# A change to a kernel

A Trainium2 kernel in Tile for eight cores. Each change is traced through the code before it is run; then its result is given, and at the end why.

## The inputs

From the reference program:

~~~python
kernel_name = 'mk_vit_tower_d1_tok_img768_r4_a41bc5'
~~~

The reference program's inputs, by name, type and shape, before any split over the cores:

~~~text
x: bfloat16 [16, 3, 96, 96]
L0_tok_conv_w: bfloat16 [192, 3, 16, 16]
L0_tok_conv_b: bfloat16 [192]
L0_tok_pos_table: bfloat16 [1024, 192]
L0_attn_w_in: bfloat16 [576, 192]
L0_attn_w_out: bfloat16 [192, 192]
L0_ffn_Wg: bfloat16 [128, 192]
L0_ffn_e_bias: bfloat16 [128]
L0_ffn_W_gate_up: bfloat16 [128, 192, 928]
L0_ffn_W_down: bfloat16 [128, 464, 192]
L0_ffn_Wsg: bfloat16 [192, 928]
L0_ffn_Wsu: bfloat16 [192, 928]
L0_ffn_Wsd: bfloat16 [928, 192]
~~~

## The kernel

This version passes the check below. Parts that the changes do not touch are left out, as marked.

~~~python
import contextlib
import numpy as np
import ml_dtypes
import concourse.bass as bass
from concourse import mybir
F32 = mybir.dt.float32
BF = mybir.dt.bfloat16
HF = mybir.dt.float16
I16 = mybir.dt.int16
I32 = mybir.dt.int32
ALU = mybir.AluOpType
ACT = mybir.ActivationFunctionType
AX = mybir.AxisListType
ALL8 = ("core_a", "core_b", "hbm")
NT = 6
CH = 96
T = 72
TP = 80
def input_shard_spec():
    return {"x": (ALL8, None, None, None)}
def _consts():
    bf = ml_dtypes.bfloat16
# ... lines 23 to 37 left out
    cb[81, 488:560] = 1.0
    jt = np.zeros((8, 128, NT), np.float32)
    for p in range(8):
        jt[p] = (p + 1 + 8 * np.arange(NT))[None, :]
    return ca.astype(bf), cb.astype(bf), jt
def kernel(tc, ins, outs):
# ... lines 44 to 48 left out
    V, S, P, G, Q = nc.vector, nc.scalar, nc.tensor, nc.gpsimd, nc.sync
    with contextlib.ExitStack() as es:
        sb = es.enter_context(tc.sbuf_pool(name="sb", bufs=1))
        ev1 = sb.tile([1, 8, 4], F32, name="ev1")
        ev2 = sb.tile([1, 8], F32, name="ev2")
        ev3 = sb.tile([1, 8, 8], F32, name="ev3")
        ev4 = sb.tile([1, 8], F32, name="ev4")
        ev5 = sb.tile([1, 8], F32, name="ev5")
        ev6 = sb.tile([96, 8, 12], F32, name="ev6")
        ev7 = sb.tile([96, 8, 4], F32, name="ev7")
        x2all = sb.tile([128, 5, 192], BF, name="x2all")
        wpall = sb.tile([128, 8, 82], BF, name="wpall")
        wwall = sb.tile([128, 8, 80], BF, name="wwall")
        rcv = sb.tile([TP, 8, 192], BF, name="rcv")
        fin = sb.tile([36, 8, 2, 192], BF, name="fin")
        x = ins["x"]
        ptab = ins["L0_tok_pos_table"]
        wgu_d, wd_d = ins["L0_ffn_W_gate_up"], ins["L0_ffn_W_down"]
        xs = sb.tile([96, 12, 96], BF, name="xs")
        def load_x(eng, b, c, sft):
            eng.dma_start(out=xs[32 * c + sft:32 * c + 32:2, 6 * b:6 * b + 6, 0:96 - 8 * sft],
                          in_=x[b, c].rearrange("(f k) w -> k f w", k=16)[:, :, 8 * sft:96])
        posA = sb.tile([82, 192], BF, name="posA")
        posB = sb.tile([81, 192], BF, name="posB")
        def load_pos(eng, k):
            src = ptab[k * 512:k * 512 + 480, :].rearrange("(l r) c -> l r c", r=160)[:, 0:27, :]
            eng.dma_start(out=(posB if k else posA)[0:81, :], in_=src)
        man = tc.manual_schedule(engines={mybir.EngineType.PE, mybir.EngineType.Activation, mybir.EngineType.DVE, mybir.EngineType.Pool})
        man.__enter__()
        dum = sb.tile([1, 4], F32, name="dum")
        V.memset(dum[:], 0.0)
        wz = sb.tile([128, 512], BF, name="wz")
        V.memset(wz[:], 0.0)
        cw = sb.tile([96, 2, 768], BF, name="cw")
        ca = sb.tile([128, 128], BF, name="ca")
        cb = sb.tile([128, 632], BF, name="cb")
        win = sb.tile([96, 6, 192], BF, name="win")
        wout = sb.tile([96, 2, 192], BF, name="wout")
        Q.dma_start(out=cw[:], in_=ins["L0_tok_conv_w"].rearrange("(t p) c k q -> p t (c k q)", p=96))
        S.dma_start(out=ca[:], in_=ca_d[:, :])
        load_x(G, 0, 0, 0)
        load_x(S, 0, 1, 0)
        S.activation(out=dum[0:1, 2:3], in_=dum[0:1, 3:4], func=ACT.Sqrt)
        Q.dma_start(out=win[:], in_=ins["L0_attn_w_in"].rearrange("(p t) c -> p t c", t=6))
        load_x(G, 0, 0, 1)
        load_x(Q, 0, 1, 1)
        load_x(G, 0, 2, 0)
        load_x(Q, 1, 1, 0)
        load_x(G, 0, 2, 1)
        load_x(Q, 1, 1, 1)
        load_x(G, 1, 0, 0)
        load_x(Q, 1, 2, 0)
        load_x(G, 1, 0, 1)
        load_x(G, 1, 2, 1)
        Q.dma_start(out=cb[:], in_=cb_d[:, :])
        load_pos(G, 0)
        load_pos(Q, 1)
        Q.dma_start(out=posA[81:82, :], in_=ins["L0_tok_conv_b"].rearrange("(o c) -> o c", o=1))
        Q.dma_start(out=wout[:], in_=ins["L0_attn_w_out"].rearrange("(p t) c -> p t c", t=2))
        wg = sb.tile([128, 192], BF, name="wg")
        Q.dma_start(out=wg[:], in_=ins["L0_ffn_Wg"][:, :])
        ebias = sb.tile([T, 128], BF, name="ebias")
        Q.dma_start(out=ebias[:], in_=ins["L0_ffn_e_bias"].rearrange("(o c) -> o c", o=1).broadcast_to([T, 128]))
        jcol = sb.tile([128, NT], F32, name="jcol")
        pid = Q.partition_id()
        Q.dma_start(out=jcol[:], in_=jt_d[bass.ds(pid, 1)].rearrange("o p j -> (o p) j"))
        wsg = sb.tile([96, 2, 928], BF, name="wsg")
        Q.dma_start(out=wsg[:], in_=ins["L0_ffn_Wsg"].rearrange("(k p) f -> p k f", k=2))
        wsu = sb.tile([96, 2, 928], BF, name="wsu")
        Q.dma_start(out=wsu[:], in_=ins["L0_ffn_Wsu"].rearrange("(k p) f -> p k f", k=2))
        wsd = sb.tile([116, 4, 384], BF, name="wsd")
        Q.dma_start(out=wsd[:], in_=ins["L0_ffn_Wsd"].rearrange("(a p b) f -> p a (b f)", a=4, b=2))
        cc = es.enter_context(tc.collective(
            replica_groups=[list(range(8))],
            shared_outs=[ev1[:], ev2[:], ev3[:], ev4[:], ev5[:], ev6[:], ev7[:], x2all[:], wpall[:], wwall[:], rcv[:], fin[:]], sems=12))
        sems = list(cc.sems)
        def xchg(k, out, in_, **kw):
            inc = cc.remote_dma_broadcast_einops(out, in_, remote_sem=sems[k], **kw)
            return lambda: cc.wait_inc(sems[k], inc, acquire=[out])
        idb = ca[:]
        tri = cb[:, 0:128]
        oneb = cb[:, 128:256]
        rind = cb[0:8, 256:384]
        slot = cb[:, 384:480]
        iotae = cb[:, 480:481]
        oha = cb[0:82, 488:560]
        ohb = cb[0:81, 560:632]
        onef = sb.tile([1, 128], F32, name="onef")
        V.memset(onef[:], 1.0 / 127.0)
        o127 = sb.tile([1, 128], F32, name="o127")
        V.memset(o127[:], 127.0)
        n1024 = sb.tile([128, 1], F32, name="n1024")
        V.memset(n1024[:], -1024.0)
        thr2 = sb.tile([128, 2], F32, name="thr2")
        V.memset(thr2[:, 0:1], 0.5)
        V.memset(thr2[:, 1:2], 96.5)
        eps5 = sb.tile([128, 1], F32, name="eps5")
        V.memset(eps5[:], 1e-5)
        vpad = sb.tile([96, 2, 2, 128], BF, name="vpad")
        V.memset(vpad[:], 0.0)
        apad = sb.tile([108, 4, 2, 64], BF, name="apad")
        V.memset(apad[:], 0.0)
        VM = sb.tile([128, 4, 384], BF, name="VM")
        V.memset(VM[:], 0.0)
        st1 = sb.tile([128, 4], F32, name="st1")
        V.memset(st1[:], 1e-8)
        st3 = sb.tile([128, 8], F32, name="st3")
        V.memset(st3[:], 3.0e38)
        x2b = sb.tile([TP, 192], BF, name="x2b")
        V.memset(x2b[:], 0.0)
        wp_ = sb.tile([128, 82], BF, name="wp_")
        V.memset(wp_[:], -1024.0)
        ww_ = sb.tile([128, 80], BF, name="ww_")
        V.memset(ww_[:], 0.0)
        oneT = sb.tile([128, T], F32, name="oneT")
        V.memset(oneT[:], 1.0)
        chs = sb.tile([T, 130], F32, name="chs")
        V.memset(chs[:], 3.0e38)
        idft = sb.tile([128, 128], F32, name="idft")
        G.tensor_copy(out=idft[:], in_=ca[:])
        idf = idft[:]
        hmt = sb.tile([96, 6], F32, name="hmt")
        G.tensor_copy(out=hmt[:], in_=cb[0:96, 481:487])
        with tc.psum_pool(name="psA", bufs=1) as ps:
            def ptile(shape, dt=F32, tag="tp", bufs=3):
                return ps.tile(shape, dt, tag=tag, bufs=bufs, name=tag)
            wps = ptile([128, 512], F32, "ht", 1)
            def heat(n, cols=256):
                for _ in range(n):
                    P.matmul(wps[:, 0:cols], lhsT=wz[:, 0:128], rhs=wz[:, 0:cols], start=True, stop=True)
            heat(7, 512)
            def colred(st, n, op, name):
                tp = ptile([n, 128], F32, "st", 2)
                P.transpose(tp[:], st, idf)
                r = sb.tile([n, 1], F32, name=name)
                V.tensor_reduce(out=r[:], in_=tp[:], op=op, axis=AX.X)
                return r
            def bcred(row, mul, f, op, name, n=8):
                o = ptile([128, n * f], F32, "st", 2)
                P.matmul(o[:], lhsT=mul[:], rhs=row, start=True, stop=True)
                g = sb.tile([128, f], F32, name=name)
                V.tensor_reduce(out=g[:], in_=o[:].rearrange("p (r f) -> p f r", r=n), op=op, axis=AX.X)
                return g
            def recip(a, n, name):
                r = sb.tile([128, n], F32, name=name)
                V.reciprocal(out=r[:], in_=a)
                return r
            cwp = sb.tile([96, 8, 2, 96], BF, name="cwp")
            cwv = cw[:].rearrange("p t (r m) -> p m t r", m=8)
            V.tensor_copy(out=cwp[:, 0:4], in_=cwv[:, 0:4])
            V.tensor_copy(out=cwp[:, 4:8], in_=cwv[:, 4:8])
            sw = sb.tile([128, 2], F32, name="sw")
            isw = sb.tile([128, 2], F32, name="isw")
            def wmax(i):
                tpw = ptile([1, 96], F32, "st", 2)
                P.transpose(tpw[:], wmx[:, i:i + 1], idf[0:96, 0:96])
                wm = sb.tile([1, 1], F32, name=f"wm{i}")
                V.tensor_reduce(out=wm[:], in_=tpw[:], op=ALU.max, axis=AX.X)
                return wm
            def wscale(i, wm):
                wb = ptile([128, 1], F32, "st", 2)
                P.matmul(wb[:], lhsT=onef[:], rhs=wm[:], start=True, stop=True)
                V.tensor_scalar(out=sw[:, i:i + 1], in0=wb[:], scalar1=1e-8 / 127.0, scalar2=None, op0=ALU.max)
                V.reciprocal(out=isw[:, i:i + 1], in_=sw[:, i:i + 1])
            wmx = sb.tile([96, 2], F32, name="wmx")
            V.tensor_reduce(out=wmx[:, 0:1], in_=win[:].rearrange("p a b -> p (a b)"), op=ALU.max, axis=AX.X, apply_absolute_value=True)
            cT = sb.tile([96, 8, 192], BF, name="cT")
            for g4 in range(2):
                tp = ptile([96, 4, 192], BF)
                for kk in range(4):
                    for t in range(2):
                        P.transpose(tp[:, kk, t * 96:t * 96 + 96], cwp[:, g4 * 4 + kk, t], idb[0:96, 0:96])
                (V.tensor_copy if g4 % 2 else S.copy)(out=cT[:, g4 * 4:g4 * 4 + 4, :], in_=tp[:])
            wraw = []
            for c in range(2):
                tp = ptile([96, 6, 96], BF)
                for t in range(6):
                    P.transpose(tp[:, t, :], win[:, t, c * 96:c * 96 + 96], idb[0:96, 0:96])
                wr = sb.tile([96, 576], BF, name=f"wraw{c}")
                S.copy(out=wr[:].rearrange("k (p t) -> k t p", t=6), in_=tp[:])
# ... lines 229 to 236 left out
            for k in range(8):
                P.matmul(hps[:], lhsT=xsf[:, k::16], rhs=cT[:, k, :], start=(k == 0), stop=False)
            P.matmul(hps[:], lhsT=ohb, rhs=posB[:], start=False, stop=False)
            P.matmul(hps[:], lhsT=oha, rhs=posA[:], start=False, stop=True)
            wq = [sb.tile([96, 576], I16, name=f"wq{c}") for c in range(2)]
            wT = [sb.tile([96, 576], HF, name=f"wT{c}") for c in range(2)]
            V.tensor_scalar(out=wq[0][:], in0=wraw[0][:], scalar1=isw[0:96, 0:1], scalar2=None, op0=ALU.mult)
            S.activation(out=wq[1][:], in_=wraw[1][:], func=ACT.Copy, scale=isw[0:96, 0:1])
            V.tensor_copy(out=wT[0][:], in_=wq[0][:])
            V.tensor_scalar(out=st1[96:128, 0:3], in0=isw[96:128, 0:1].to_broadcast([32, 3]), scalar1=1e-8, scalar2=None, op0=ALU.mult)
            h0 = sb.tile([T, 192], F32, name="h0")
            st_ln = sb.tile([T, 6], F32, name="st_ln")
            mv_ln = sb.tile([T, 2], F32, name="mv_ln")
            V.bn_stats(out=st_ln[:], in_=hps[:])
            V.bn_aggr(out=mv_ln[:], in_=st_ln[:])
            sd_ln = sb.tile([T, 1], F32, name="sd_ln")
            S.activation(out=sd_ln[:], in_=mv_ln[:, 1:2], func=ACT.Sqrt, bias=eps5[0:T, :])
            xT = sb.tile([96, 2, T], F32, name="xT")
            xh = sb.tile([96, 2, T], HF, name="xh")
            xo = sb.tile([96, 2, T], HF, name="xo")
            heat(10)
            V.tensor_copy(out=wT[1][:], in_=wq[1][:])
            rs_ln = sb.tile([T, 1], F32, name="rs_ln")
            V.reciprocal(out=rs_ln[:], in_=sd_ln[:])
            xl = sb.tile([T, 192], F32, name="xl")
# ... lines 262 to 271 left out
            woq = sb.tile([96, 2, 2, 96], I16, name="woq")
            woT = sb.tile([96, 2, 192], BF, name="woT")
# ... lines 274 to 283 left out
            for c in range(2):
                for t in range(2):
                    P.transpose(tpo[:, c, t, :], wout[:, t, c * 96:c * 96 + 96], idb[0:96, 0:96])
            S.activation(out=dum[0:1, 2:3], in_=sd_ln[0:1, 0:1], func=ACT.Exp, scale=0.0)
            wgT = sb.tile([96, 2, 128], F32, name="wgT")
            for i, dst in enumerate((qkq, qkk, qkv)):
# ... lines 290 to 294 left out
            w4 = sb.tile([128, 1], F32, name="w4")
# ... lines 296 to 302 left out
            tqs = [sb.tile([96, 2, T], I16, name=f"tq{i}") for i in range(3)]
            qm = sb.tile([96, 2, 2, 6, 36], BF, name="qm")
            tq0 = tqs[0][:].rearrange("p c (i n) -> p c i n", i=2)
            ki = sb.tile([96, 2, T], BF, name="ki")
            S.activation(out=tqs[1][:], in_=qkk[:], func=ACT.Copy, scale=f1[0:96, 1:2])
            V.tensor_scalar(out=tqs[0][:], in0=qkq[:], scalar1=f1[0:96, 0:1], scalar2=None, op0=ALU.mult)
            for h in range(3):
                V.tensor_scalar(out=qm[:, :, :, h, :], in0=tq0, scalar1=hmt[:, h:h + 1], scalar2=None, op0=ALU.mult)
            V.tensor_copy(out=ki[:], in_=tqs[1][:])
            S.activation(out=qm[:, :, :, 5, :], in_=tq0, func=ACT.Copy, scale=hmt[:, 5:6])
            for h in (3, 4):
                V.tensor_scalar(out=qm[:, :, :, h, :], in0=tq0, scalar1=hmt[:, h:h + 1], scalar2=None, op0=ALU.mult)
            S.activation(out=tqs[2][:], in_=qkv[:], func=ACT.Copy, scale=f1[0:96, 2:3])
            st2 = sb.tile([128, 1], F32, name="st2")
            V.tensor_scalar(out=st2[:], in0=f1[:, 0:1], scalar1=f1[:, 1:2], scalar2=r4[:], op0=ALU.mult, op1=ALU.mult)
# ... lines 318 to 330 left out
            rowm = sb.tile([108, 8], F32, name="rowm")
            V.tensor_reduce(out=rowm[:], in_=sp[:], op=ALU.max, axis=AX.X)
            sqk = sb.tile([128, 1], F32, name="sqk")
# ... lines 334 to 336 left out
            for c in range(2):
                for i in range(2):
                    P.matmul(vt[:, c * 2 + i, :], lhsT=vpad[:, c, i, :], rhs=idb[0:96, 0:96], start=True, stop=True)
            S.copy(out=VM[0:36, :, 0:336].rearrange("p b (i s) -> p b i s", s=112)[:, :, :, 0:16],
                   in_=vt[0:36, :, 0:48].rearrange("p b (i d) -> p b i d", d=16))
# ... lines 342 to 348 left out
            ss = sb.tile([128, 1], F32, name="ss")
            S1 = sb.tile([108, 8, 36], I16, name="S1")
            Ex = sb.tile([108, 8, 36], F32, name="Ex")
            rmx = sb.tile([108, 8], I16, name="rmx")
            H = [slice(0, 4), slice(4, 8)]
            V.tensor_scalar(out=rmx[:], in0=rowm[:], scalar1=f2[0:108, :], scalar2=None, op0=ALU.mult)
            V.tensor_scalar(out=S1[:, H[0]], in0=sp[:, H[0]], scalar1=f2[0:108, :], scalar2=None, op0=ALU.mult)
            V.tensor_scalar(out=ss[:], in0=g2[:], scalar1=sqk[:], scalar2=None, op0=ALU.mult)
            V.tensor_tensor(out=S1[:, H[0]], in0=S1[:, H[0]], in1=rmx[:, H[0]].unsqueeze(2).to_broadcast([108, 4, 36]), op=ALU.subtract)
            S.activation(out=Ex[:, H[0]], in_=S1[:, H[0]], func=ACT.Exp, scale=ss[0:108, :])
            V.tensor_scalar(out=S1[:, H[1]], in0=sp[:, H[1]], scalar1=f2[0:108, :], scalar2=None, op0=ALU.mult)
            V.tensor_tensor(out=S1[:, H[1]], in0=S1[:, H[1]], in1=rmx[:, H[1]].unsqueeze(2).to_broadcast([108, 4, 36]), op=ALU.subtract)
            S.activation(out=Ex[:, H[1]], in_=S1[:, H[1]], func=ACT.Exp, scale=ss[0:108, :])
            heat(16)
            for hf in H:
# ... lines 364 to 368 left out
            rs = sb.tile([108, 8], F32, name="rs")
            V.reciprocal(out=rs[:], in_=st3[0:108, :])
            V.tensor_tensor(out=Ex[:], in0=Ex[:], in1=rs[:].unsqueeze(2).to_broadcast([108, 8, 36]), op=ALU.mult)
            wscale(1, wm1)
            s1v = sb.tile([128, 1], F32, name="s1v")
# ... lines 374 to 380 left out
            aT = sb.tile([128, 4, 108], BF, name="aT")
            st4 = sb.tile([128, 1], F32, name="st4")
            heat(5)
            for q2 in range(2):
                V.tensor_scalar(out=apad[:, 2 * q2:2 * q2 + 2, :, 0:36], in0=Ex[:, 4 * q2:4 * q2 + 4].rearrange("p (b t) k -> p b t k", t=2),
                                scalar1=f3[0:108, :], scalar2=128.0, op0=ALU.mult, op1=ALU.add)
                for b in (2 * q2, 2 * q2 + 1):
                    P.transpose(tp[:, b, :], apad[:, b].rearrange("p t k -> p (t k)"), idb[0:108, 0:108])
            V.tensor_scalar(out=st4[:], in0=f3[:], scalar1=rv8[:], scalar2=None, op0=ALU.mult)
            V.tensor_scalar(out=aT[:], in0=tp[:], scalar1=-128.0, scalar2=None, op0=ALU.add)
# ... lines 391 to 404 left out
            sav = sb.tile([128, 1], F32, name="sav")
# ... lines 406 to 412 left out
            ct = sb.tile([96, 2, T], I16, name="ct")
            V.tensor_scalar(out=ct[:], in0=cp[:], scalar1=f4[0:96, :], scalar2=None, op0=ALU.mult)
            ci = sb.tile([96, 2, T], BF, name="ci")
            V.tensor_copy(out=ci[:], in_=ct[:])
            st5 = sb.tile([128, 1], F32, name="st5")
            V.tensor_scalar(out=st5[:], in0=f4[:], scalar1=rav[:], scalar2=None, op0=ALU.mult)
            S.activation(out=dum[0:1, 0:1], in_=f4[0:1, :], func=ACT.Sqrt)
            heat(9)
            yp = ptile([96, 2, T], F32, "mm", 2)
# ... lines 422 to 428 left out
            sco = sb.tile([128, 1], F32, name="sco")
            V.tensor_scalar(out=sco[:], in0=g4[:], scalar1=sav[:], scalar2=None, op0=ALU.mult)
            xq = sb.tile([96, 2, T], F32, name="xq")
            xqh = sb.tile([96, 2, T], I16, name="xqh")
            V.tensor_scalar(out=xqh[:], in0=xT[:], scalar1=f1[0:96, 3:4], scalar2=None, op0=ALU.mult)
            V.tensor_scalar(out=xq[:], in0=xqh[:], scalar1=g1[0:96, 3:4], scalar2=None, op0=ALU.mult)
            wgm = sb.tile([128, 6], F32, name="wgm")
            V.bn_stats(out=wgm[:], in_=wg[:])
            wgv = sb.tile([128, 2], F32, name="wgv")
            V.bn_aggr(out=wgv[:], in_=wgm[:])
            wgc = sb.tile([128, 192], F32, name="wgc")
# ... lines 440 to 444 left out
            sy = sb.tile([128, 1], F32, name="sy")
            r = sb.tile([96, 2, T], F32, name="r")
            yq = sb.tile([96, 2, T], I16, name="yq")
# ... lines 448 to 455 left out
            st6 = sb.tile([96, 12], F32, name="st6")
# ... lines 457 to 459 left out
            st7 = sb.tile([96, 4], F32, name="st7")
# ... lines 461 to 464 left out
            mv = sb.tile([96, 2, 2], F32, name="mv")
            for c in range(2):
                V.bn_aggr(out=mv[:, c, :], in_=ev6[:, :, 6 * c:6 * c + 6])
            rs6 = sb.tile([96, 2], F32, name="rs6")
            sd6 = sb.tile([96, 2], F32, name="sd6")
            S.activation(out=sd6[:], in_=mv[:, :, 1], func=ACT.Sqrt, bias=eps5[0:96, :])
            w7()
            gx = sb.tile([96, 2], F32, name="gx")
            V.tensor_reduce(out=gx[:], in_=ev7[:, :, 0:2].rearrange("p r f -> p f r"), op=ALU.max, axis=AX.X)
            gn = sb.tile([96, 2], F32, name="gn")
# ... lines 475 to 477 left out
            V.tensor_tensor(out=gx[:], in0=gx[:], in1=gn[:], op=ALU.max)
            V.reciprocal(out=rs6[:], in_=sd6[:])
            gs = sb.tile([96, 2], F32, name="gs")
            V.tensor_tensor(out=gs[:], in0=gx[:], in1=rs6[:], op=ALU.mult)
            heat(24)
            tp7 = ptile([1, 2, 96], F32, "st", 2)
            for c in range(2):
                P.transpose(tp7[:, c, :], gs[:, c:c + 1], idf[0:96, 0:96])
            rn = sb.tile([96, 2, T], F32, name="rn")
            V.tensor_scalar(out=rn[:, 0], in0=r[:, 0], scalar1=mv[:, 0, 0:1], scalar2=rs6[:, 0:1], op0=ALU.subtract, op1=ALU.mult)
            m7 = sb.tile([1, 1], F32, name="m7")
            V.tensor_reduce(out=m7[:], in_=tp7[:].rearrange("o c p -> o (c p)"), op=ALU.max, axis=AX.X)
            heat(3)
            b7 = ptile([128, 1], F32, "st", 2)
            P.matmul(b7[:], lhsT=onef[:], rhs=m7[:], start=True, stop=True)
            V.tensor_scalar(out=rn[:, 1], in0=r[:, 1], scalar1=mv[:, 1, 0:1], scalar2=rs6[:, 1:2], op0=ALU.subtract, op1=ALU.mult)
            heat(8)
            s7 = sb.tile([128, 1], F32, name="s7")
            V.tensor_scalar(out=s7[:], in0=b7[:], scalar1=1e-8 / 127.0, scalar2=None, op0=ALU.max)
            f7 = recip(s7[:], 1, "f7")
            rnh = sb.tile([96, 2, T], I16, name="rnh")
            V.tensor_scalar(out=rnh[:], in0=rn[:], scalar1=f7[0:96, :], scalar2=None, op0=ALU.mult)
            rq = sb.tile([96, 2, T], BF, name="rq")
            V.tensor_copy(out=rq[:], in_=rnh[:])
            hp = ptile([T, 192], F32, "mm", 2)
            for c in range(2):
                P.matmul(hp[:, 96 * c:96 * c + 96], lhsT=rq[:, c, :], rhs=idb[0:96, 0:96], start=True, stop=True)
            h1 = sb.tile([T, 192], F32, name="h1")
            V.scalar_tensor_tensor(out=h1[:], in0=hp[:], scalar=s7[0:T, :], in1=h0[:], op0=ALU.mult, op1=ALU.add)
            heat(3)
            tph = ptile([96, 2, T], F32)
            for k in range(2):
                P.transpose(tph[:, k, :], h1[:, 96 * k:96 * k + 96], idf[0:T, 0:T])
            st_l2 = sb.tile([T, 6], F32, name="st_l2")
            V.bn_stats(out=st_l2[:], in_=h1[:])
            mv_l2 = sb.tile([T, 2], F32, name="mv_l2")
            V.bn_aggr(out=mv_l2[:], in_=st_l2[:])
            sd_l2 = sb.tile([T, 1], F32, name="sd_l2")
            S.activation(out=sd_l2[:], in_=mv_l2[:, 1:2], func=ACT.Sqrt, bias=eps5[0:T, :])
            S.activation(out=dum[0:1, 0:1], in_=sd_l2[0:1, :], func=ACT.Sigmoid)
            h1T = sb.tile([96, 2, T], F32, name="h1T")
            V.tensor_copy(out=h1T[:], in_=tph[:])
            rs_l2 = sb.tile([T, 1], F32, name="rs_l2")
            V.reciprocal(out=rs_l2[:], in_=sd_l2[:])
            heat(5)
            lp = ptile([T, 128], F32, "mm", 2)
            for k in range(2):
                P.matmul(lp[:], lhsT=h1T[:, k, :], rhs=wgT[:, k, :], start=(k == 0), stop=(k == 1))
            V.tensor_scalar(out=x2b[0:T, :], in0=h1[:], scalar1=mv_l2[:, 0:1], scalar2=rs_l2[:], op0=ALU.subtract, op1=ALU.mult)
            heat(3)
            wx2 = xchg(6, x2all[:], x2b[:], repeat="R (t q) c -> S (R q) t c", sizes={"q": 16})
            tp = ptile([96, 2, T], BF)
            for k in range(2):
                P.transpose(tp[:, k, :], x2b[0:T, 96 * k:96 * k + 96], idb[0:T, 0:T])
            sig = sb.tile([T, 128], F32, name="sig")
            S.activation(out=sig[:], in_=lp[:], func=ACT.Sigmoid, scale=rs_l2[:])
            x2Tb = sb.tile([96, 2, T], BF, name="x2Tb")
            S.copy(out=x2Tb[:], in_=tp[:])
            heat(8)
            sint = sb.tile([116, 8, T], BF, name="sint")
            sgp, sup = [None, None], [None, None]
            def sh_gu(hf):
                gp = ptile([116, 4, CH], F32)
                up = ptile([116, 4, CH], F32)
                for w_, dst in ((wsg, gp), (wsu, up)):
                    for m in range(4):
                        st = (2 * hf + m // 2) * 232 + m % 2
                        for k in range(2):
                            P.matmul(dst[:, m, 0:T], lhsT=w_[:, k, st:st + 231:2], rhs=x2Tb[:, k, :], start=(k == 0), stop=(k == 1))
                sgp[hf], sup[hf] = gp, up
            def sh_act(hf):
                sg = sb.tile([116, 4, T], BF, name=f"ssg{hf}")
                S.activation(out=sg[:], in_=sgp[hf][:, :, 0:T], func=ACT.Silu)
                return sg
            S.activation(out=dum[0:1, 1:2], in_=sig[0:1, 0:1], func=ACT.Silu)
            V.tensor_tensor(out=chs[:, 0:128], in0=sig[:], in1=ebias[:], op=ALU.add)
            mx8 = sb.tile([T, 8], F32, name="mx8")
            V.max(out=mx8[:], in_=chs[:])
            rep = sb.tile([T, 130], F32, name="rep")
            V.match_replace(out=rep[:], in_to_replace=mx8[:], in_values=chs[:], imm_value=-3.0e38)
            msk = sb.tile([T, 128], BF, name="msk")
            V.tensor_tensor(out=msk[:], in0=rep[:, 0:128], in1=chs[:, 0:128], op=ALU.not_equal)
            sh_gu(0)
            tpm = ptile([128, T], BF, "st", 2)
            P.transpose(tpm[:], msk[:], idb[0:T, 0:T])
            big = sb.tile([128, T], F32, name="big")
            S.activation(out=big[:], in_=tpm[:], func=ACT.Identity, scale=1100.0, bias=n1024[:])
            cs = sb.tile([128, T], F32, name="cs")
            V.tensor_tensor_scan(out=cs[:], data0=oneT[:], data1=tpm[:], initial=0.0, op0=ALU.mult, op1=ALU.add)
            V.tensor_tensor(out=wp_[:, 0:T], in0=cs[:], in1=big[:], op=ALU.min)
            G.tensor_copy(out=wp_[:, 80:81], in_=cs[:, T - 1:T])
            wpo = xchg(7, wpall[:], wp_[:], repeat="R p f -> S p R f")
            sg0 = sh_act(0)
            wsel = sb.tile([T, 128], F32, name="wsel")
            wsum = sb.tile([T, 1], F32, name="wsum")
            V.scalar_tensor_tensor(out=wsel[:], in0=sig[:], scalar=1.0, in1=msk[:], op0=ALU.mult, op1=ALU.mult, accum_out=wsum[:])
            V.tensor_scalar(out=wsum[:], in0=wsum[:], scalar1=1e-20, scalar2=None, op0=ALU.add)
            V.reciprocal(out=wsum[:], in_=wsum[:])
            wselb = sb.tile([T, 128], BF, name="wselb")
            V.tensor_scalar(out=wselb[:], in0=wsel[:], scalar1=wsum[:], scalar2=2.5, op0=ALU.mult, op1=ALU.mult)
            heat(4)
            sh_gu(1)
            heat(4)
            tpw = ptile([128, T], BF, "st", 2)
            P.transpose(tpw[:], wselb[:], idb[0:T, 0:T])
            sg1 = sh_act(1)
            S.copy(out=ww_[:, 0:T], in_=tpw[:])
            www = xchg(8, wwall[:], ww_[:], repeat="R p f -> S p R f")
            V.tensor_tensor(out=sint[:, 0:4, :], in0=sup[0][:, :, 0:T], in1=sg0[:], op=ALU.mult)
            V.tensor_tensor(out=sint[:, 4:8, :], in0=sup[1][:, :, 0:T], in1=sg1[:], op=ALU.mult)
            hsh = sb.tile([T, 192], F32, name="hsh")
            wpo()
            cnt = wpall[:, :, 80]
            tot = sb.tile([128, 1], F32, name="tot")
            V.tensor_reduce(out=tot[:], in_=cnt, op=ALU.add, axis=AX.X)
            ab = sb.tile([128, 2], BF, name="ab")
            V.tensor_tensor(out=ab[:], in0=tot[:].to_broadcast([128, 2]), in1=thr2[:], op=ALU.is_gt)
            heat(7)
            ip = ptile([128, 2], F32, "st", 2)
            P.matmul(ip[:], lhsT=tri, rhs=ab[:], start=True, stop=False, skip_group_check=True)
            P.matmul(ip[:, 1:2], lhsT=oneb, rhs=ab[:, 0:1], start=False, stop=True, skip_group_check=True)
            ntp = ptile([1, 2], F32, "st", 2)
            P.matmul(ntp[:], lhsT=oneb[:, 0:1], rhs=ab[:], start=True, stop=True)
            inc = sb.tile([128, 8], F32, name="inc")
            V.tensor_tensor_scan(out=inc[:], data0=oneT[:, 0:8], data1=cnt, initial=0.0, op0=ALU.mult, op1=ALU.add)
            idx = sb.tile([128, 2], F32, name="idx")
            V.tensor_tensor(out=idx[:], in0=ip[:], in1=ab[:], op=ALU.mult)
            ysh = ptile([T, 192], F32, "mm", 2)
            def ysh_mm(ms):
                for m in ms:
                    P.matmul(ysh[:], lhsT=sint[:, m, :], rhs=wsd[:, m // 2, 192 * (m % 2):192 * (m % 2) + 192], start=(m == 0), stop=(m == 7))
            ysh_mm(range(3))
            sel = sb.tile([128, 2, NT], BF, name="sel")
            V.tensor_tensor(out=sel[:], in0=jcol[:, 0:NT].unsqueeze(1).to_broadcast([128, 2, NT]), in1=idx[:].unsqueeze(2).to_broadcast([128, 2, NT]), op=ALU.is_equal)
            ep = ptile([1, NT], F32, "st", 2)
            P.matmul(ep[:], lhsT=iotae, rhs=sel[:, 0, :], start=True, stop=False)
            P.matmul(ep[:], lhsT=iotae, rhs=sel[:, 1, :], start=False, stop=True)
            off = sb.tile([128, 8], BF, name="off")
            V.tensor_tensor(out=off[:], in0=inc[:], in1=cnt, op=ALU.subtract)
            s2 = sb.tile([128, 2, NT], BF, name="s2")
            V.tensor_tensor(out=s2[:, 0, :], in0=sel[:, 0, :], in1=sel[:, 1, :], op=ALU.add)
            V.tensor_scalar(out=s2[:, 1, :], in0=sel[:, 1, :], scalar1=-96.0, scalar2=None, op0=ALU.mult)
            ei = sb.tile([1, NT], I32, name="ei")
            V.tensor_copy(out=ei[:], in_=ep[:])
            nti = sb.tile([1, 2], F32, name="nti")
            V.tensor_copy(out=nti[:], in_=ntp[:])
            nt_i = sb.tile([1, 1], I32, name="nt_i")
            V.tensor_tensor(out=nt_i[:], in0=nti[:, 0:1], in1=nti[:, 1:2], op=ALU.add)
            wgu, wdn = [], []
            def load_w(e, a, b, halves=1):
                n = 928 // halves
                for f0 in range(0, 928, n):
                    Q.dma_start(out=a[:, :, f0:f0 + n], in_=wgu_d[bass.ds(e, 1)].rearrange("o (k p) f -> p (o k) f", k=2)[:, :, f0:f0 + n])
                Q.dma_start(out=b[:], in_=wd_d[bass.ds(e, 1)].rearrange("o (a p b) f -> p (o a) (b f)", a=2, b=2))
            for j in range(NT):
                a = sb.tile([96, 2, 928], BF, name=f"wgu{j}")
                b = sb.tile([116, 2, 384], BF, name=f"wdn{j}")
                e = Q.value_load(ei[0:1, j:j + 1], min_val=0, max_val=127)
                load_w(e, a, b, 2 if j == 0 else 1)
                wgu.append(a)
                wdn.append(b)
            wmr0 = sb.tile([128, 5, 8, 16], BF, name="wmr0")
            S.copy(out=wmr0[:], in_=wpall[:, :, 0:80].rearrange("p r (t q) -> p t r q", q=16))
            heat(2)
            www()
            wmr1 = sb.tile([128, 5, 8, 16], BF, name="wmr1")
            S.copy(out=wmr1[:], in_=wwall[:].rearrange("p r (t q) -> p t r q", q=16))
            op_ = ptile([8, NT], F32, "st", 2)
            P.matmul(op_[:], lhsT=off[:], rhs=s2[:, 0, :], start=True, stop=False)
            P.matmul(op_[:], lhsT=oneb[:, 0:8], rhs=s2[:, 1, :], start=False, stop=True)
            offs = sb.tile([8, NT], BF, name="offs")
            V.tensor_copy(out=offs[:], in_=op_[:])
            pcp = ptile([128, 5, NT], F32, "st", 2)
            pc = sb.tile([128, 5, NT], F32, name="pc")
            pw = sb.tile([128, 5, NT], F32, name="pw")
            for t in range(5):
                P.matmul(pcp[:, t, :], lhsT=wmr0[:, t].rearrange("p r q -> p (r q)"), rhs=s2[:, 0, :], start=(t == 0), stop=False, skip_group_check=True)
            pcw = ptile([128, 5, NT], F32, "st", 2)
            for t in range(5):
                P.matmul(pcw[:, t, :], lhsT=wmr1[:, t].rearrange("p r q -> p (r q)"), rhs=s2[:, 0, :], start=True, stop=True)
            for t in range(5):
                P.matmul(pcp[:, t, :], lhsT=rind, rhs=offs[:], start=False, stop=True, skip_group_check=True)
            ysh_mm(range(3, 8))
            V.tensor_copy(out=pc[:], in_=pcp[:])
            st_ = {}
            tiles = {}
            def tl(nm, shape, dt, j):
                k = (nm, min(j, NT - 1))
                if k not in tiles:
                    tiles[k] = sb.tile(shape, dt, name=f"{nm}{k[1]}")
                return tiles[k]
            pcx = sb.tile([128, 5, 1], F32, name="pcx")
            pwx = sb.tile([128, 5, 1], F32, name="pwx")
            def cols(j):
                return (pc, pw, j) if j < NT else (pcx, pwx, 0)
            def mk_O(j):
                O = tl("O", [128, 5, CH], BF, j)
                pc_, _, c = cols(j)
                if j == 0:
                    for t in range(5):
                        V.tensor_scalar(out=O[:, t, :], in0=slot, scalar1=pc[:, t, j:j + 1], scalar2=None, op0=ALU.is_equal)
                else:
                    V.tensor_tensor(out=O[:], in0=slot.unsqueeze(1).to_broadcast([128, 5, CH]),
                                    in1=pc_[:, :, c:c + 1].to_broadcast([128, 5, CH]), op=ALU.is_equal)
                st_[j] = {"O": O}
            def mk_D(j):
                D = tl("D", [128, 5, 128], BF, j)
                _, pw_, c = cols(j)
                V.tensor_tensor(out=D[:], in0=idb.unsqueeze(1).to_broadcast([128, 5, 128]),
                                in1=pw_[:, :, c:c + 1].to_broadcast([128, 5, 128]), op=ALU.mult)
                st_[j]["D"] = D
            mk_O(0)
            wx2()
            g0p = ptile([96, 192], F32)
            def gather_mm(j, xg):
                O = st_[j]["O"]
                for t in range(5):
                    for k in range(2):
                        P.matmul(xg[:, 96 * k:96 * k + 96], lhsT=x2all[:, t, 96 * k:96 * k + 96], rhs=O[:, t, :], start=(t == 0 and k == 0), stop=(t == 4),
                                 skip_group_check=True)
                xgs = tl("xgs", [96, 2, CH], BF, j)
                V.tensor_copy(out=xgs[:].rearrange("p a b -> p (a b)"), in_=xg[:])
                st_[j].update(xgs=xgs)
            heat(1)
            V.tensor_tensor(out=hsh[:], in0=ysh[:], in1=h1[:], op=ALU.add)
            V.tensor_copy(out=pw[:], in_=pcw[:])
            gather_mm(0, g0p)
            heat(7)
        with tc.psum_pool(name="psB", bufs=1) as ps:
            def ptile(shape, dt, tag, bufs=1):
                return ps.tile(shape, dt, tag=tag, bufs=bufs, name=tag)
            acc = [ptile([128, 512], F32, f"acc{i}") for i in range(2)]
            def gather(j):
                gather_mm(j, ptile([96, 192], F32, "xg"))
            def transp(j):
                O, D = st_[j]["O"], st_[j]["D"]
                OT = tl("OT", [CH, 5, 128], BF, j)
                ota = ptile([CH, 512], F32, "ot")
                for t in range(4):
                    P.matmul(ota[:, 128 * t:128 * t + 128], lhsT=O[:, t, :], rhs=D[:, t, :], start=(t == 0), stop=True, skip_group_check=True)
                otb = st_[j]["ub"][0:CH, 384:512]
                P.matmul(otb, lhsT=O[:, 4, :], rhs=D[:, 4, :], start=True, stop=True, skip_group_check=True)
                S.copy(out=OT[:, 0:4, :].rearrange("p a b -> p (a b)"), in_=ota[:])
                S.copy(out=OT[:, 4, :], in_=otb)
                st_[j]["OT"] = OT
            def gateup(j):
# ... lines 724 to 728 left out
                for gi, dst in ((0, gp), (1, up)):
                    for m in range(4):
                        st = gi * 464 + (m // 2) * 232 + m % 2
                        for k in range(2):
                            P.matmul(dst[:, m, :], lhsT=wgu[j][:, k, st:st + 231:2], rhs=xgs[:, k, :], start=(k == 0), stop=(k == 1))
                sg = tl("sg", [116, 4, CH], BF, j)
                S.activation(out=sg[:], in_=gp[:], func=ACT.Silu)
                it = tl("it", [116, 4, CH], BF, j)
                V.tensor_tensor(out=it[:], in0=up, in1=sg[:], op=ALU.mult)
                st_[j]["it"] = it
            def down(j):
                it = st_[j]["it"]
                yp = ptile([CH, 200], F32, "y", 2)
                for m in range(4):
                    P.matmul(yp[:, 0:192], lhsT=it[:, m, :], rhs=wdn[j][:, m // 2, 192 * (m % 2):192 * (m % 2) + 192], start=(m == 0), stop=(m == 3))
                ys = tl("ys", [CH, 192], BF, j)
                S.copy(out=ys[:], in_=yp[:, 0:192])
                st_[j]["ys"] = ys
            def combine(j):
                OT, ys = st_[j]["OT"], st_[j]["ys"]
                for t, b, o, c0, c1 in ((0, 0, 0, 0, 192), (1, 0, 192, 0, 192), (2, 0, 384, 0, 128), (2, 1, 0, 128, 192), (3, 1, 64, 0, 192), (4, 1, 256, 0, 192)):
                    P.matmul(acc[b][:, o:o + c1 - c0], lhsT=OT[:, t, :], rhs=ys[:, c0:c1], start=(j == 0 and o == 0), stop=True,
                             skip_group_check=True)
            NS = NT - 1
            mk_O(1)
            mk_D(0)
            for j in range(NS):
# ... lines 756 to 762 left out
                mk_D(j + 1)
                if j + 2 < NT:
                    mk_O(j + 2)
            combine(NS - 1)
            part = sb.tile([128, 5, 192], BF, name="part")
            pf = part[:].rearrange("p a b -> p (a b)")
            def acc_out():
                V.tensor_copy(out=pf[:, 0:512], in_=acc[0][:])
                S.copy(out=pf[:, 512:960], in_=acc[1][:, 0:448])
            acc_out()
            man.__exit__(None, None, None)
            nreg = nc.values_load(nt_i[0:1, 0:1], min_val=0, max_val=256)
            with tc.If(nreg > 8 * NS):
                def round_(j):
                    gather(j)
                    gateup(j)
                    transp(j)
                    down(j)
                    combine(j)
                round_(NS)
                jcx = sb.tile([128, 1], F32, name="jcx")
                V.tensor_copy(out=jcx[:], in_=jcol[:, NS:NS + 1])
                with tc.For_i(8 * NT, nreg, 8):
                    NX = 1
                    V.tensor_scalar(out=jcx[:], in0=jcx[:], scalar1=8.0, scalar2=None, op0=ALU.add)
                    xsel = sb.tile([128, 2, 1], BF, name="xsel")
                    V.tensor_tensor(out=xsel[:, :, 0], in0=jcx[:].to_broadcast([128, 2]), in1=idx[:], op=ALU.is_equal)
                    xep = ptile([1, NX], F32, "xg")
                    P.matmul(xep[:], lhsT=iotae, rhs=xsel[:, 0, :], start=True, stop=False)
                    P.matmul(xep[:], lhsT=iotae, rhs=xsel[:, 1, :], start=False, stop=True)
                    xei = sb.tile([1, NX], I32, name="xei")
                    V.tensor_copy(out=xei[:], in_=xep[:])
                    xs2 = sb.tile([128, 2, NX], BF, name="xs2")
                    V.tensor_tensor(out=xs2[:, 0, :], in0=xsel[:, 0, :], in1=xsel[:, 1, :], op=ALU.add)
                    V.tensor_scalar(out=xs2[:, 1, :], in0=xsel[:, 1, :], scalar1=-96.0, scalar2=None, op0=ALU.mult)
                    xop = ptile([8, NX], F32, "ot")
                    P.matmul(xop[:], lhsT=off[:], rhs=xs2[:, 0, :], start=True, stop=False)
                    P.matmul(xop[:], lhsT=oneb[:, 0:8], rhs=xs2[:, 1, :], start=False, stop=True)
                    xoffs = sb.tile([8, NX], BF, name="xoffs")
                    V.tensor_copy(out=xoffs[:], in_=xop[:])
                    xpc = ptile([128, 5, NX], F32, "g")
                    for t in range(5):
                        P.matmul(xpc[:, t, :], lhsT=wmr0[:, t].rearrange("p r q -> p (r q)"), rhs=xs2[:, 0, :], start=True, stop=False)
                        P.matmul(xpc[:, t, :], lhsT=rind, rhs=xoffs[:], start=False, stop=True)
                    xpw = ptile([128, 5, NX], F32, "u")
                    for t in range(5):
                        P.matmul(xpw[:, t, :], lhsT=wmr1[:, t].rearrange("p r q -> p (r q)"), rhs=xs2[:, 0, :], start=True, stop=True)
                    V.tensor_copy(out=pcx[:], in_=xpc[:])
                    V.tensor_copy(out=pwx[:], in_=xpw[:])
                    e = Q.value_load(xei[0:1, 0:1], min_val=0, max_val=127)
                    load_w(e, wgu[NS], wdn[NS])
                    wgu.append(wgu[NS])
                    wdn.append(wdn[NS])
                    mk_O(NT)
                    mk_D(NT)
                    round_(NT)
                acc_out()
            w = xchg(9, rcv[:], part[:], rearrange="R (S q) t c -> S (t q) R c", sizes={"q": 16})
# ... lines 821 to 825 left out
            for r_ in range(8):
                P.matmul(fp[:], lhsT=idb[0:TP, 0:TP], rhs=rcv[:, r_, :], start=(r_ == 0), stop=(r_ == 7))
            ob = sb.tile([T, 192], BF, name="ob")
            V.tensor_tensor(out=ob[:], in0=fp[0:T, :], in1=hsh[:], op=ALU.add)
            w = xchg(10, fin[:], ob[:], repeat="R (p e) f -> S p R e f", sizes={"e": 2})
            w()
        Q.dma_start(out=outs[0].rearrange("b t f -> (b t) f").rearrange("(r p e) f -> p r (e f)", r=8, e=2),
                    in_=fin[:].rearrange("p r e f -> p r (e f)"))
~~~

## The check

Each version is built for the chip and then run in the instruction-level simulator with its race detector on. The run must end, and the outputs must be finite and agree with the reference within bounds. A version can fail by a data race, a semaphore race, a deadlock, NaN or inf, wrong values, a read of memory that it has not written, or a refusal by the build. The simulator fills memory that was never written with NaN and refuses most reads of bytes that still belong to an earlier tile. Tile gives a tile its slot at its first write; tiles of one tag take their slots in the order in which the code first writes them, while other ready work may be reordered; a deadlock over slots is found when the kernel is built. The race detector takes semaphore waits and drains, with what follows from them, as order. Queue order serves between TensorE's matmuls and transposes, except in the row-tile case below; on another engine it does not order a compute instruction's write after an earlier compute instruction's read, whatever the distance. It also counts as data races, when nothing orders them, two engines on one PSUM bank and 32-partition quadrant, reads included; two matmuls from different row tiles of one tiling mode into one bank and quadrant; and two Pool instructions in which different Q7 cores both read or both write the same 16 partitions, the cores being counted from each operand's start partition. A wait on an engine's compute instruction covers its earlier compute instructions. Most reads of SBUF or PSUM bytes last written under another tensor's name are refused, padding included.

## Change 1, to the kernel above

~~~diff
--- before.py
+++ after.py
@@ -137,8 +137,9 @@
         V.memset(onef[:], 1.0 / 127.0)
         o127 = sb.tile([1, 128], F32, name="o127")
         V.memset(o127[:], 127.0)
-        n1024 = sb.tile([128, 1], F32, name="n1024")
+        n1024 = sb.tile([1, T], BF, name="n1024")
         V.memset(n1024[:], -1024.0)
+        id1104 = sb.tile([T, T], BF, name="id1104")
         thr2 = sb.tile([128, 2], F32, name="thr2")
         V.memset(thr2[:, 0:1], 0.5)
         V.memset(thr2[:, 1:2], 96.5)
@@ -549,6 +550,7 @@
                 sg = sb.tile([116, 4, T], BF, name=f"ssg{hf}")
                 S.activation(out=sg[:], in_=sgp[hf][:, :, 0:T], func=ACT.Silu)
                 return sg
+            G.tensor_scalar(out=id1104[:], in0=idb[0:T, 0:T], scalar1=1104.0, scalar2=None, op0=ALU.mult)
             S.activation(out=dum[0:1, 1:2], in_=sig[0:1, 0:1], func=ACT.Silu)
             V.tensor_tensor(out=chs[:, 0:128], in0=sig[:], in1=ebias[:], op=ALU.add)
             mx8 = sb.tile([T, 8], F32, name="mx8")
@@ -557,11 +559,12 @@
             V.match_replace(out=rep[:], in_to_replace=mx8[:], in_values=chs[:], imm_value=-3.0e38)
             msk = sb.tile([T, 128], BF, name="msk")
             V.tensor_tensor(out=msk[:], in0=rep[:, 0:128], in1=chs[:, 0:128], op=ALU.not_equal)
+            big = ptile([128, T], F32, "st", 2)
+            P.matmul(big[:], lhsT=oneb[0:1, :], rhs=n1024[:], start=True, stop=False)
             sh_gu(0)
             tpm = ptile([128, T], BF, "st", 2)
             P.transpose(tpm[:], msk[:], idb[0:T, 0:T])
-            big = sb.tile([128, T], F32, name="big")
-            S.activation(out=big[:], in_=tpm[:], func=ACT.Identity, scale=1100.0, bias=n1024[:])
+            P.matmul(big[:], lhsT=msk[:], rhs=id1104[:], start=False, stop=True)
             cs = sb.tile([128, T], F32, name="cs")
             V.tensor_tensor_scan(out=cs[:], data0=oneT[:], data1=tpm[:], initial=0.0, op0=ALU.mult, op1=ALU.add)
             V.tensor_tensor(out=wp_[:, 0:T], in0=cs[:], in1=big[:], op=ALU.min)
@@ -596,31 +599,33 @@
             ip = ptile([128, 2], F32, "st", 2)
             P.matmul(ip[:], lhsT=tri, rhs=ab[:], start=True, stop=False, skip_group_check=True)
             P.matmul(ip[:, 1:2], lhsT=oneb, rhs=ab[:, 0:1], start=False, stop=True, skip_group_check=True)
-            ntp = ptile([1, 2], F32, "st", 2)
-            P.matmul(ntp[:], lhsT=oneb[:, 0:1], rhs=ab[:], start=True, stop=True)
+            ntp = ptile([1, 2 + NT], F32, "st", 2)
+            P.matmul(ntp[:, 0:2], lhsT=oneb[:, 0:1], rhs=ab[:], start=True, stop=True)
+            abf = sb.tile([128, 2], F32, name="abf")
+            V.tensor_copy(out=abf[:], in_=ab[:])
             inc = sb.tile([128, 8], F32, name="inc")
             V.tensor_tensor_scan(out=inc[:], data0=oneT[:, 0:8], data1=cnt, initial=0.0, op0=ALU.mult, op1=ALU.add)
-            idx = sb.tile([128, 2], F32, name="idx")
-            V.tensor_tensor(out=idx[:], in0=ip[:], in1=ab[:], op=ALU.mult)
             ysh = ptile([T, 192], F32, "mm", 2)
             def ysh_mm(ms):
                 for m in ms:
                     P.matmul(ysh[:], lhsT=sint[:, m, :], rhs=wsd[:, m // 2, 192 * (m % 2):192 * (m % 2) + 192], start=(m == 0), stop=(m == 7))
             ysh_mm(range(3))
             sel = sb.tile([128, 2, NT], BF, name="sel")
-            V.tensor_tensor(out=sel[:], in0=jcol[:, 0:NT].unsqueeze(1).to_broadcast([128, 2, NT]), in1=idx[:].unsqueeze(2).to_broadcast([128, 2, NT]), op=ALU.is_equal)
-            ep = ptile([1, NT], F32, "st", 2)
-            P.matmul(ep[:], lhsT=iotae, rhs=sel[:, 0, :], start=True, stop=False)
-            P.matmul(ep[:], lhsT=iotae, rhs=sel[:, 1, :], start=False, stop=True)
+            for i in range(2):
+                V.tensor_scalar(out=sel[:, i, :], in0=jcol[:, 0:NT], scalar1=ip[:, i:i + 1], scalar2=abf[:, i:i + 1], op0=ALU.is_equal, op1=ALU.mult)
+            P.matmul(ntp[:, 2:2 + NT], lhsT=iotae, rhs=sel[:, 0, :], start=True, stop=False)
+            P.matmul(ntp[:, 2:2 + NT], lhsT=iotae, rhs=sel[:, 1, :], start=False, stop=True)
             off = sb.tile([128, 8], BF, name="off")
             V.tensor_tensor(out=off[:], in0=inc[:], in1=cnt, op=ALU.subtract)
             s2 = sb.tile([128, 2, NT], BF, name="s2")
             V.tensor_tensor(out=s2[:, 0, :], in0=sel[:, 0, :], in1=sel[:, 1, :], op=ALU.add)
             V.tensor_scalar(out=s2[:, 1, :], in0=sel[:, 1, :], scalar1=-96.0, scalar2=None, op0=ALU.mult)
             ei = sb.tile([1, NT], I32, name="ei")
-            V.tensor_copy(out=ei[:], in_=ep[:])
+            V.tensor_copy(out=ei[:], in_=ntp[:, 2:2 + NT])
+            idx = sb.tile([128, 2], F32, name="idx")
+            V.tensor_tensor(out=idx[:], in0=ip[:], in1=ab[:], op=ALU.mult)
             nti = sb.tile([1, 2], F32, name="nti")
-            V.tensor_copy(out=nti[:], in_=ntp[:])
+            V.tensor_copy(out=nti[:], in_=ntp[:, 0:2])
             nt_i = sb.tile([1, 1], I32, name="nt_i")
             V.tensor_tensor(out=nt_i[:], in0=nti[:, 0:1], in1=nti[:, 1:2], op=ALU.add)
             wgu, wdn = [], []
@@ -632,7 +637,8 @@
             for j in range(NT):
                 a = sb.tile([96, 2, 928], BF, name=f"wgu{j}")
                 b = sb.tile([116, 2, 384], BF, name=f"wdn{j}")
-                e = Q.value_load(ei[0:1, j:j + 1], min_val=0, max_val=127)
+                e = nc.values_load(ei[0:1, j:j + 1], engines=[mybir.EngineType.SP], min_val=0, max_val=127,
+                                   skip_runtime_bounds_check_because="the index is a sum over a one-hot column of 0 to 127, or 0")
                 load_w(e, a, b, 2 if j == 0 else 1)
                 wgu.append(a)
                 wdn.append(b)
~~~

### Trace

1. The hunks in order.
   - Constants: `n1024` goes from [128,1] F32 to [1,72] BF; a new SBUF tile `id1104` [72,72] BF is declared.
   - Before the Silu dummy: a Pool `tensor_scalar` writes `id1104` from `idb[0:T, 0:T]`.
   - Mask part: `big` moves from SBUF to PSUM tag "st"; two matmuls replace the ScalarE Identity activation.
   - Routing part: `ntp` grows to [1,8] and takes over `ep`; new `abf` [128,2] F32; `sel` is built by two `tensor_scalar` with `ip` and `abf` as pointer scalars; `idx` moves below `ei`.
   - Loads: `Q.value_load` becomes `nc.values_load` with `engines=[mybir.EngineType.SP]` and no runtime bounds check.

2. Values of `big`. In bf16 the spacing between 1024 and 2048 is 8. 1104 = 8 × 138 and 1024 are both exact, so neither constant is rounded. The first matmul has lhsT [1,128] and rhs [1,72], giving [128,72] of -1024 if `oneb` is ones. The filling of `cb` is left out, but the printed uses of `oneb` as a column sum over `ab` need ones. The second has lhsT `msk` [72,128] and rhs `id1104` [72,72], giving 1104·msk transposed. The sum is 80 where selected and -1024 otherwise; formerly 76 and -1024. `cs` is at most 72, so `min` gives `cs` or -1024 in both versions. The values agree.

3. Does the accumulation of `big` survive the instructions between? The first matmul has `start=True, stop=False`, then `sh_gu(0)` runs 32 matmuls into two "tp" tiles, then the transpose goes into `tpm`. The Trainium skill's PSUM page says `first_mm` clears bits over one bank and the quadrants written. `big` and `tpm` hold the two different "st" slots, and each slot is padded to a bank. So no clear touches the bank of `big`, and the closing matmul adds onto set bits in all four quadrants.

4. Row tiles. The first `big` matmul contracts over partition 0 and the second over partitions 0 to 71. Both operands start at partition 0, so there are no two row positions of one tiling mode. TensorE order covers the two writes.

5. Slots of "st" (two banks). The sequence is now `big`, `tpm`, `tpw`, `ip`, `ntp`, `op_`, `pcp`, `pcw`; `ep` is gone.
   - `big` needs a slot from `tp7` or `b7`, whose readers `m7` and `s7` are far earlier.
   - `tpw` needs `big` or `tpm` released: the scan and `min` stand before `wselb` on VectorE, and `wselb` does not depend on `tpw`.
   - `ip` and `ntp` then need the remaining one and `tpw`, whose reader is the ScalarE copy to `ww_`.
   - Could the later `idx` block `op_`? `op_` needs `ip` or `ntp` free. `idx` needs only `ip` and `ab`; `nti` needs only `ntp`. Both are on VectorE before `offs`, the first VectorE instruction that waits on `op_`.
   - `pcp` takes the second freed slot, and `pcw` waits for `offs` to release `op_`; the matmuls of `op_` precede it on TensorE. No cycle forms.

6. The shared `ntp` bank. `ntp[:, 0:2]` is written with start and stop both True, so its group is closed. `ntp[:, 2:8]` then starts with `start=True`, which clears bits but leaves data, and the second matmul into the same six columns adds. Nothing accumulates onto columns 0:2 afterwards, so `nti` reads the retained counts. Does VectorE read this bank while TensorE writes? The reads are `ei` and `nti`, both issued after the last write to the tile; Tile orders accesses of two engines to one bank. No collision.

7. `sel`. Is a PSUM pointer scalar legal? `ip[:, i:i + 1]` is F32 in PSUM, `abf[:, i:i + 1]` is F32 in SBUF, `in0` is `jcol` F32 in SBUF. The Trainium skill's VectorE page requires two [P,1] scalars of one dtype, which explains `abf`; the PSUM limit of one tensor input does not count pointer scalars. All start at partition 0, so no quadrant differs.
   Result: (jcol == ip)·ab. Formerly jcol == ip·ab. `jt` is p+1+8j, hence at least 1, so the old product 0 never matched; the new form gives 0 too. With ab = 1 they are equal. For j = 0, a middle j and j = 5 the one-hot columns are the same.

8. Who writes before each new read? `abf` is copied from `ab` before `sel`. `id1104` rows 0:72, columns 0:72 are written by Pool, exactly what the matmul reads. `n1024` is set over its whole [1,72]. `idx` is now written after `ei`; its printed reader is `xsel` in the overflow loop, later. `ab` and `ip` are still live at that point. `n1024` has no other printed use.

9. The Pool instruction. It reads `ca` and writes `id1104`, both SBUF and both from partition 0, so core k serves the same 16 partitions in each operand. The next Pool compute, the copy to `wp_[:, 80:81]`, also starts at partition 0. TensorE's read of `id1104` is a tracked dependency.

10. The removed activation. ScalarE no longer reads `tpm`, so its only reader is the scan. `min` has one PSUM input, `big`, with `cs` in SBUF. The semaphores that went with the activation were Tile's own. The ScalarE table order loses only the Identity.

11. The index load. `nc.values_load` is already called for `nt_i`, and its single result is used as a scalar. Here it is restricted to SP, the queue that issues `load_w`. `ei` sums `iotae` over at most one matching expert, so by the reason given it lies in 0 to 127 and dropping the check removes no needed guard. Whether the keyword arguments are accepted inside the manual section is builder behaviour that the code does not show; SP is not among the manually scheduled engines.

12. Weighing. Values, banks, slots and first writes all close. The riskiest new access is `ntp[:, 2:2 + NT]` started in the bank that still holds the counts; it closes because the first group carries `stop=True` and a start clears bits, not data. The interleaved `big` group closes on the two separate "st" banks. A small doubt remains about the arguments of `values_load`. The forecast is that the version passes.

Verdict before the run: it passes the check (chance of passing: 88 in 100).

### Result

The version passed the check.

## Why change 1 passed

A near version deadlocked:

~~~text
concourse.bass_interp.DeadlockException: Deadlock detected!
Tile st_904 (needed by I-905, InstMatmult from kernel.py::617) is waiting for a slot of tag 'st' (without tag= or offset=, a tile's tag is its name) of pool 'psA' (bufs=2); all of that tag's slots are held by st_888, st_891.
If the tiles on a line above must be live at the same time, raise bufs= for their tag or give some of them another tag.
Core 0, ins I-906, InstMatmult from kernel.py::618 deadlocked waiting for instruction I-905, InstMatmult from kernel.py::617 to start in instruction I-906
[cut]
~~~

From that version to this one (the hunks that bear on the fault; one other is left out):

~~~diff
--- before.py
+++ after.py
@@ -600,6 +600,6 @@
             P.matmul(ip[:], lhsT=tri, rhs=ab[:], start=True, stop=False, skip_group_check=True)
             P.matmul(ip[:, 1:2], lhsT=oneb, rhs=ab[:, 0:1], start=False, stop=True, skip_group_check=True)
-            ntp = ptile([1, 2], F32, "st", 2)
-            P.matmul(ntp[:], lhsT=oneb[:, 0:1], rhs=ab[:], start=True, stop=True)
+            ntp = ptile([1, 2 + NT], F32, "st", 2)
+            P.matmul(ntp[:, 0:2], lhsT=oneb[:, 0:1], rhs=ab[:], start=True, stop=True)
             abf = sb.tile([128, 2], F32, name="abf")
             V.tensor_copy(out=abf[:], in_=ab[:])
@@ -614,7 +614,6 @@
             for i in range(2):
                 V.tensor_scalar(out=sel[:, i, :], in0=jcol[:, 0:NT], scalar1=ip[:, i:i + 1], scalar2=abf[:, i:i + 1], op0=ALU.is_equal, op1=ALU.mult)
-            ep = ptile([1, NT], F32, "st", 2)
-            P.matmul(ep[:], lhsT=iotae, rhs=sel[:, 0, :], start=True, stop=False)
-            P.matmul(ep[:], lhsT=iotae, rhs=sel[:, 1, :], start=False, stop=True)
+            P.matmul(ntp[:, 2:2 + NT], lhsT=iotae, rhs=sel[:, 0, :], start=True, stop=False)
+            P.matmul(ntp[:, 2:2 + NT], lhsT=iotae, rhs=sel[:, 1, :], start=False, stop=True)
             off = sb.tile([128, 8], BF, name="off")
             V.tensor_tensor(out=off[:], in0=inc[:], in1=cnt, op=ALU.subtract)
@@ -623,9 +622,9 @@
             V.tensor_scalar(out=s2[:, 1, :], in0=sel[:, 1, :], scalar1=-96.0, scalar2=None, op0=ALU.mult)
             ei = sb.tile([1, NT], I32, name="ei")
-            V.tensor_copy(out=ei[:], in_=ep[:])
+            V.tensor_copy(out=ei[:], in_=ntp[:, 2:2 + NT])
             idx = sb.tile([128, 2], F32, name="idx")
             V.tensor_tensor(out=idx[:], in0=ip[:], in1=ab[:], op=ALU.mult)
             nti = sb.tile([1, 2], F32, name="nti")
-            V.tensor_copy(out=nti[:], in_=ntp[:])
+            V.tensor_copy(out=nti[:], in_=ntp[:, 0:2])
             nt_i = sb.tile([1, 1], I32, name="nt_i")
             V.tensor_tensor(out=nt_i[:], in0=nti[:, 0:1], in1=nti[:, 1:2], op=ALU.add)
~~~

The fragile place is tag "st": two slots, and `idx` now stands after `ei`. In the near version `ep` was a third "st" tile after `ip` and `ntp`. The message stops at its first matmul: st_904, needed by I-905, waits while st_888 and st_891 hold both slots. By the near version's line numbers, kernel.py::617 is that matmul. The message does not name the holders, but tiles of one tag are first written in code order and neither `ip` nor `ntp` has had its last reader yet, so the two slots are theirs.

The last printed reader of `ip` is `V.tensor_tensor(out=idx[:], in0=ip[:], in1=ab[:], op=ALU.mult)`, and of `ntp` the copy to `nti`. Both stand behind the copy to `ei` on VectorE, which the manual schedule holds in code order. `ei` reads `ep`, and `ep` needs one of those slots, so the cycle closes.

`ntp = ptile([1, 2 + NT], F32, "st", 2)` removes the third tile: the expert sums go into `ntp[:, 2:2 + NT]`, `ei` needs no new slot, and `idx` and `nti` follow. In the kernel before the change `ep` was a separate tile too, but there `idx` preceded `sel`, so `ip` could be released before `ep` was needed.

The deciding rule, that a tile waits for a free slot of its tag, comes from the message. Sharing the bank is sound by the PSUM page: a start clears bits, not data, and nothing later accumulates onto columns 0:2.

The trace in hindsight. The forecast was right. Step 5 decided it: it notes that `ep` is gone, asks whether the later `idx` can block a slot, and finds `idx` and `nti` ahead of `offs`. It did not see that the late `idx` would be fatal with `ep` kept, and step 12 named the shared `ntp` columns as the riskiest place instead.

Step 3 is false in "`sh_gu(0)` runs 32 matmuls": two weights, four `m` and two `k` make 16. Step 12's "closes because the first group carries `stop=True`", like step 6's "so its group is closed", leans on a flag that by the PSUM page has no observable effect on hardware. What keeps the counts is that a start clears bits, not data, as step 12 also says, and that nothing adds to columns 0:2 later, as step 6 says.

The pass settles the doubt of step 11 about the load's arguments. Step 2 rested on left-out `_consts` lines for `oneb`.

To carry over. When a tile's last reader is moved later on a manually scheduled engine, check whether an instruction now ahead of that reader needs a new tile of the same tag, and count the tag's slots there.
